# A change to a kernel

A Trainium2 kernel in raw Bass. Each change is traced through the code before it is run; then its result is given, and at the end why.

## The inputs

From the reference program:

~~~python
kernel_name = 'mk_seq_postln_d1_jaxref_r4_5f08f1'
~~~

The reference program's inputs, by name, type and shape:

~~~text
L0_attn_x: float32 [2, 2048, 256]
L0_attn_w_in: float32 [256, 1288]
L0_attn_conv_w: float32 [768, 4]
L0_attn_conv_b: float32 [768]
L0_attn_dt_bias: float32 [8]
L0_attn_a_log: float32 [8]
L0_attn_d_skip: float32 [8]
L0_attn_norm_w: float32 [512]
L0_attn_w_out: float32 [512, 256]
L0_attn_w_fc: float32 [256, 1024]
L0_attn_w_proj: float32 [1024, 256]
L0_ffn_w1_w: float32 [1024, 256]
L0_ffn_w1_s: float32 [1024]
L0_ffn_w2_w: float32 [1024, 256]
L0_ffn_w2_s: float32 [1024]
L0_ffn_h1_w: float32 [1024, 1024]
L0_ffn_h1_s: float32 [1024]
L0_ffn_h2_w: float32 [1024, 1024]
L0_ffn_h2_s: float32 [1024]
L0_ffn_w3_w: float32 [256, 1024]
L0_ffn_w3_s: float32 [256]
~~~

## The kernel

This version passes the check below. Parts that the changes do not touch are left out, as marked.

~~~python
from contextlib import ExitStack
import concourse.bass as bass
from concourse import mybir
F32 = mybir.dt.float32
F32R = mybir.dt.float32r
I32 = mybir.dt.int32
BF16 = mybir.dt.bfloat16
ALU = mybir.AluOpType
ACT = mybir.ActivationFunctionType
AX = mybir.AxisListType
P = 128
TILE = 512
CH = TILE // P
D = 256
KD = D // P
INNER = 512
KI = INNER // P
HEADS = 8
# ... lines 19 to 23 left out
PROJ = 2 * INNER + 2 * P + HEADS
HID = 4 * D
KH = HID // P
EPS_OUT = 1.1920929e-07
# ... lines 28 to 43 stand in the diff
def dve_items(more):
    order = ["yoff0", "ydiag0"]
    order += ["yT0", "yoff1", "ydiag1"] + ["xnT0", "xnT1"] * more + ["wo0"]
    order += ["yT1", "yoff2", "ydiag2", "wo1"] + ["dtv"] * more
    order += ["yT2", "yoff3", "ydiag3", "wo2"]
    return order + ["yT3", "wo3", "hT0", "hT1"]
def hi_items(order):
# ... lines 51 to 57 stand in the diff
TAIL = orders([f"fc{j}" for j in range(3, KH)], [])
ACT_BANKS, DVE_BANKS = 2, 3
assert len(LOOP[0]) % ACT_BANKS == 0 and len(LOOP[1]) % DVE_BANKS == 0
# ... lines 61 to 68 left out
        self.orders = orders
        self.first = [sum(len(o[n]) for o in before) for n in range(3)]
        self.base = [f + len(o) * i for f, o in zip(self.first, orders)]
    def act(self, name):
        return self.base[0] + self.orders[0].index(name)
# ... lines 74 to 84 left out
def post_ln_block(nc, x, w_in, conv_w, conv_b, dt_bias, a_log, d_skip, norm_w, w_out, w_fc, w_proj,
                  w_ffn, s1, s2, sh1, sh2, s3, out, seq_len):
    N = x.shape[0]
    TILES = N // TILE
# ... lines 89 to 96 left out
    w_last = Where(LAST, 0, (HEAD, FIRST) + (LOOP,) * (TILES - 2))
    w_tail = Where(TAIL, 0, (HEAD, FIRST) + (LOOP,) * (TILES - 2) + (LAST,))
    ctx = ExitStack()
    with ctx:
        def sb(name, shape, dt=F32, into=ctx):
            return into.enter_context(nc.sbuf_tensor(name, shape, dt))
        def sem(name):
            return ctx.enter_context(nc.semaphore(name))
# ... lines 105 to 131 left out
        banks = [ctx.enter_context(nc.psum_tensor(f"bank{i}", [P, 512], F32)) for i in range(8)]
        raw = nc.dram_tensor("ffn_raw", (P, FFN_WORDS), F32, kind="Internal").ap()
        x1_dram = nc.dram_tensor("x1_rows", (N, D), F32, kind="Internal").ap()
        ident, ones = sb("ident", [P, P]), sb("ones", [P, P])
        eps = sb("eps", [P, 4])
        lowsum = sb("lowsum", [P, TILES * CHECKS])
        w_in_hi, w_in_lo = sb("w_in_hi", [P, KD, PROJ], F32R), sb("w_in_lo", [P, KD, PROJ], F32R)
# ... lines 139 to 143 left out
        s_masks = sem("masks_ready")
# ... lines 145 to 147 left out
        s_wlo = sem("weight_lo_ready")
# ... lines 149 to 156 left out
        a_ctx = ctx.enter_context(ExitStack())
        A = lambda name, shape, dt=F32: sb(name, shape, dt, a_ctx)
# ... lines 159 to 165 stand in the diff
        w_fc_hi, w_fc_lo = A("w_fc_hi", [P, KD, HID], F32R), A("w_fc_lo", [P, KD, HID], F32R)
        w_pj_hi, w_pj_lo = A("w_pj_hi", [P, KH, D], F32R), A("w_pj_lo", [P, KH, D], F32R)
        conv_w_sb, conv_b_sb = A("conv_w_sb", [P, MC, TAPS]), A("conv_b_sb", [P, MC])
        dt_bias_b, neg_a, dskip_b = A("dt_bias_b", [P, HEADS]), A("neg_a", [P, HEADS]), A("dskip_b", [P, HEADS])
        norm_w_sb, a_log_b = A("norm_w_sb", [P, KI]), A("a_log_b", [P, HEADS])
        x_res = A("x_res", [P, CH, D])
        junk = A("junk", [P, INNER])
        xn = A("xn", [P, CH, D])
        xnT_hi, xnT_lo = A("xnT_hi", [P, KD, TILE], F32R), A("xnT_lo", [P, KD, TILE], F32R)
# ... lines 175 to 181 stand in the diff
        a = a4[:, 0, :]
        dec = A("dec", [P, 3, CH * HEADS])
        stat = A("stat", [P, 9, CH])
# ... lines 185 to 187 left out
        to_l, from_s = A("to_l", [P, HEADS, P], F32R), A("from_s", [P, CH, P], F32R)
        E = A("E", [P, 2, HEADS, P])
        GB = A("GB", [P, 2, 2 * P])
        xt, u, ud, y = (A(n, [P, 2, INNER]) for n in ("xt", "u", "ud", "y"))
        S = A("S", [P, 2, INNER])
# ... lines 193 to 197 left out
        MB = 3
# ... lines 199 to 204 left out
        st_bank = banks[5]
        pj_banks = banks[6:8]
        staged = [(xp[:].rearrange("p m n -> p (m n)")[:, 0:KD * PROJ], w_in_hi, w_in_lo, w_in),
# ... lines 208 to 212 left out
        s_xres = sem("x_kept")
        s_rsx = sem("x_rstd_ready")
# ... lines 215 to 220 stand in the diff
        s_di = sem("dve_item_ready")
        s_dd = sem("dve_item_drained")
# ... lines 223 to 228 stand in the diff
        s_start = sem("halo_and_state_cleared")
        s_own = sem("own_masks_ready")
        s_chi = sem("sum_hi_ready")
        s_clo = sem("sum_lo_ready")
# ... lines 233 to 244 left out
        s_cum = sem("sums_to_chunk_middle_ready")
# ... lines 246 to 255 left out
        s_sum = sem("low_bits_summed")
        s_as = sem("act_step")
# ... lines 258 to 264 stand in the diff
                def load_x(t, at):
                    ge(sp, s_xn, CH * t)
# ... lines 267 to 316 left out
                tile(i, i * ROWS, None, (i - 2) * ROWS, i * PIECE, i * PIECE + PART, None)
                store_x1(TILES - 2, (TILES - 2) * ROWS)
# ... lines 319 to 325 stand in the diff
                sp.wait_ge(s_x1o, 16 * (TILES - 1) + 1)
                sp.dma_start(x_in[:], rows(x1_dram, 0)).then_inc(s_x1i, 16)
                store_x1(TILES - 1, (TILES - 1) * TILE * D)
            @block.tensor
            def _(pe):
                def three(o, hi, lo, rhi, rlo, first, last):
                    pe.matmul(o, lo, rhi, start=first, stop=False, skip_group_check=True)
                    pe.matmul(o, hi, rlo, start=False, stop=False, skip_group_check=True)
                    return pe.matmul(o, hi, rhi, start=False, stop=last, skip_group_check=True)
                def act_item(w, name):
                    pe.wait_ge(s_ad, w.act(name) + 1)
                    return banks[w.act_bank(name)]
                def dve_item(w, name):
                    pe.wait_ge(s_dd, w.dve(name) + 1)
                    return banks[w.dve_bank(name)]
                def dve_drained(w, name):
                    pe.wait_ge(s_dd, w.dve(name) + 1 + DVE_BANKS)
                def turn_xn(w, t):
                    pe.wait_ge(s_xn, CH * t + CH)
                    for k in range(KD):
                        b = dve_item(w, f"xnT{k}")
                        for c in range(CH):
                            last = pe.transpose(b[:, c * P:(c + 1) * P], xn[:, c, k * P:(k + 1) * P], ident[:])
                        last.then_inc(s_di, 1)
                def xbc(w, m):
                    b = act_item(w, f"xbc{m}")
                    cols = slice(INNER + m * P, INNER + (m + 1) * P)
                    for k in range(KD):
                        last = three(b[:], w_in_hi[:, k, cols], w_in_lo[:, k, cols],
# ... lines 355 to 372 stand in the diff
                    tok = slice(c * P, (c + 1) * P)
# ... lines 374 to 385 stand in the diff
                    b = act_item(w, f"xt{c}")
                    pe.wait_ge(s_xc, MC * i + MC - 1)
                    for m in range(KI):
                        last = pe.transpose(b[:, m * P:(m + 1) * P], xc[:, m, tok], ident[:])
                    last.then_inc(s_ai, 1)
                def turn_b(w, i, c):
                    tok = slice(c * P, (c + 1) * P)
# ... lines 393 to 395 left out
                    pe.matmul(b[:, 0:P], xc[:, KI, tok], xc[:, KI + 1, tok], start=True, stop=True,
                              skip_group_check=True).then_inc(s_ai, 1)
                def exponents(w, i, c):
                    for n, name in enumerate(("dlo", "dhi")):
                        b = act_item(w, f"{name}{c}")
# ... lines 401 to 415 stand in the diff
                    pe.wait_ge(s_sup, CH * i + c + 1)
                    pe.matmul(b[:], xc[:, KI + 1, tok], S[:, c % 2, :], start=True, stop=True).then_inc(s_di, 1)
                    b = dve_item(w, f"ydiag{c}")
                    pe.wait_ge(s_EG, CH * i + c + 1)
                    pe.wait_ge(s_u, 3 * (CH * i + c) + 2)
                    for n in range(HEADS):
# ... lines 422 to 427 stand in the diff
                    pe.wait_ge(s_y, CH * i + c + 1)
                    for k in range(KI):
                        last = pe.transpose(b[:, k * P:(k + 1) * P], y[:, c % 2, k * P:(k + 1) * P], ident[:])
                    last.then_inc(s_di, 1)
                def out_rows(w, i, c):
                    b = dve_item(w, f"wo{c}")
                    dve_drained(w, f"yT{c}")
                    for k in range(KI):
                        last = three(b[:, 0:D], yT_hi[:, k, :], yT_lo[:, k, :],
                                     w_out_hi[:, k, :], w_out_lo[:, k, :], k == 0, k == KI - 1)
                    last.then_inc(s_di, 1)
                def turn_h(w):
                    for k in range(KD):
                        b = dve_item(w, f"hT{k}")
                        dve_drained(w, f"wo{CH - 1}")
                        for c in range(CH):
                            last = pe.transpose(b[:, c * P:(c + 1) * P], h[:, c, k * P:(k + 1) * P], ident[:])
                        last.then_inc(s_di, 1)
                def fc(w, j, turned=None):
# ... lines 447 to 449 left out
                    cols = slice(j * P, (j + 1) * P)
                    for k in range(KD):
                        last = three(b[:], w_fc_hi[:, k, cols], w_fc_lo[:, k, cols],
                                     hT_hi[:, k, :], hT_lo[:, k, :], k == 0, k == KD - 1)
                    last.then_inc(s_ai, 1)
                def proj(i, j):
# ... lines 456 to 458 left out
                    for c in range(CH):
                        tok = slice(c * P, (c + 1) * P)
                        o = pj_banks[c // 2][:, (c % 2) * D:(c % 2 + 1) * D]
                        last = three(o, m_hi[:, j % MB, tok], m_lo[:, j % MB, tok], w_pj_hi[:, j, :],
                                     w_pj_lo[:, j, :], j == 0 and c % 2 == 0, j == KH - 1)
                    last.then_inc(s_pj, 1)
                def iteration(w, i, mlp, more):
                    turn_x(w, i, 0)
# ... lines 467 to 473 stand in the diff
                    main(w, i, 0)
                    if mlp:
# ... lines 476 to 495 left out
                    out_rows(w, i, 0)
# ... lines 497 to 504 stand in the diff
                        fc(w, 7)
                    turn_x(w, i, 3)
                    if mlp:
                        proj(i - 1, 6)
                    turn_b(w, i, 3)
                    if more:
                        xbc(w, 4)
                        xbc(w, 0)
# ... lines 513 to 519 stand in the diff
                    main(w, i, 3)
                    if more:
                        xbc(w, 1)
                        xbc(w, 2)
                    out_rows(w, i, 2)
                    if more:
                        xbc(w, 3)
                        xbc(w, 5)
                    turn_y(w, i, 3)
                    if more:
                        z_rows(w, 0)
# ... lines 531 to 537 stand in the diff
                        z_rows(w, 3)
                    fc(w, 0, w)
                    fc(w, 1)
                    fc(w, 2)
# ... lines 542 to 556 stand in the diff
                with pe.Fori(2, TILES - 1) as i:
                    iteration(w_loop(i), i, True, True)
                iteration(w_last, TILES - 1, True, False)
# ... lines 560 to 566 left out
            def _(act):
                LOG_EXP = "natural_log_exp_and_others"
                act.sem_inc(s_ad, ACT_BANKS)
                X_STEPS, DT_STEPS = CH + 1, 2
                C_STEPS, H_STEPS = 2 * CH, CH + 1
                def item(w, name):
                    act.wait_ge(s_ai, w.act(name) + 1)
                    return banks[w.act_bank(name)]
                def hi_part(w, name, dst):
                    act.wait_ge(s_di, w.dve(name) + 1)
                    nc.scalar.activation(dst, banks[w.dve_bank(name)][:], ACT.Copy).then_inc(s_hi, 1)
                def x_rms(step, t):
# ... lines 579 to 583 left out
                    nc.scalar.activation(rsx, lnx, ACT.Exp, scale=-0.5).then_inc(s_rsx, 1)
# ... lines 585 to 587 left out
                def xbc(w, t, m):
                    b = item(w, f"xbc{m}")
                    if m == CONV_ORDER[0]:
                        ge(act, s_halo, t)
# ... lines 592 to 600 stand in the diff
                    step.link(nc.scalar.activation(e_dt, ab_dt, ACT.Exp, scale=-1.0))
                    nc.scalar.activation(ln_dt, e_dt, ACT.Ln, bias=eps[:, 2:3]).then_inc(s_dtl, 1)
                def z_silu(w, t, c):
                    b = item(w, f"z{c}")
                    if c == 0:
                        ge(act, s_y, CH * t)
                    nc.scalar.activation(z_s[:, c, :], b[:], ACT.Silu).then_inc(s_ad, 1)
# ... lines 608 to 612 left out
                def rows(w, i, c):
# ... lines 614 to 616 left out
                    nc.scalar.activation(xt[:, c % 2, :], b[:], ACT.Copy).then_inc(s_ad, 1)
                def scores(w, i, c):
                    b = item(w, f"gb{c}")
                    if c >= 2:
                        act.wait_ge(s_si, CH * i + c - 1)
                        act.wait_ge(s_EG, CH * i + c - 1)
                    nc.scalar.activation(GB[:, c % 2, :], b[:, 0:2 * P], ACT.Copy).then_inc(s_ad, 1)
                def decays(w, i, c):
                    for half, name in enumerate(("dlo", "dhi")):
                        b = item(w, f"{name}{c}")
                        if c >= 2:
                            act.wait_ge(s_di, w.dve(f"ydiag{c - 2}") + 1)
# ... lines 629 to 635 stand in the diff
                def gate_rms(step, w, i, c):
# ... lines 637 to 641 left out
                    nc.scalar.activation(rsy[:, c:c + 1], lny[:, c:c + 1], ACT.Exp, scale=-0.5).then_inc(s_rsy, 1)
# ... lines 643 to 661 left out
                def fc(w, t, j):
# ... lines 663 to 665 left out
                    nc.scalar.activation(m_fc[:, j % 2, :], b[:], ACT.Relu).then_inc(s_ad, 1)
                def fc_square(w, t, j):
                    m = m_fc[:, j % 2, :]
                    act.wait_ge(s_ad, w.act(f"fc{j}") + 1 + ACT_BANKS)
# ... lines 670 to 673 left out
                    nc.scalar.activation(m_hi[:, j % MB, :], m, ACT.Copy).then_inc(s_mh, 1)
                def iteration(w, i, before, more):
                    mlp = before is not None
# ... lines 677 to 679 left out
                    if mlp:
# ... lines 681 to 689 stand in the diff
                    if more:
                        x_rms(step, i + 1)
                    low_sum(i, 0)
                    if mlp:
# ... lines 694 to 713 left out
                    gate_rms(step, w, i, 0)
# ... lines 715 to 722 stand in the diff
                    rows(w, i, 3)
                    if mlp:
# ... lines 725 to 769 left out
                act.preload_act_table_set(LOG_EXP)
# ... lines 771 to 783 stand in the diff
                        softplus(step, w)
                    if j % 2:
# ... lines 786 to 789 left out
                        nc.scalar.activation(flat3(staged[n][1]), staged[n][0], ACT.Copy).then_inc(s_whi, 1)
# ... lines 791 to 795 left out
                act.wait_ge(s_wlo, len(staged))
# ... lines 797 to 808 left out
            def _(pool):
                pool.memset(ident[:], 0.0).then_inc(s_masks, 1)
                pool.memset(ones[:], 1.0).then_inc(s_masks, 1)
# ... lines 812 to 818 stand in the diff
                pool.affine_select(out=tri_le[:], in_=ones[:], compare_op=ALU.is_ge, fill=0.0, base=0,
                                   pattern=[[1, P]], channel_multiplier=-1).then_inc(s_masks, 1)
                pool.affine_select(out=tri_gt[:], in_=ones[:], compare_op=ALU.is_gt, fill=0.0, base=0,
                                   pattern=[[-1, P]], channel_multiplier=1).then_inc(s_masks, 1)
# ... lines 823 to 831 stand in the diff
                    pool.wait_ge(s_wlo, n)
                    pool.wait_ge(s_whi, n + 1)
                    nc.gpsimd.tensor_tensor(flat3(lo), st, flat3(hi).bitcast(F32), ALU.subtract).then_inc(s_wlo, 1)
                bc = lambda ap: ap.unsqueeze(2).broadcast_to([P, HEADS, HDIM])
                heads = lambda ap: ap.rearrange("p (h d) -> p h d", h=HEADS)
                def decay_operands(w, t):
                    pool.wait_ge(s_clo, 2 * t + 2)
                    if w is None:
                        pool.wait_ge(s_own, 4)
                        pool.wait_ge(s_wlo, len(staged))
                    else:
                        pool.wait_ge(s_ai, w.act(f"dhi{CH - 1}") + 1)
                    nc.gpsimd.tensor_tensor(
                        to_l[:], cum_l[:].bitcast(F32).unsqueeze(1).broadcast_to([P, HEADS, P]),
                        own_head[:].unsqueeze(2).broadcast_to([P, HEADS, P]), ALU.mult).then_inc(s_dop, 1)
                    nc.gpsimd.tensor_tensor(
                        from_s[:], cum_s[:].bitcast(F32).unsqueeze(1).broadcast_to([P, CH, P]),
                        own_chunk[:].unsqueeze(2).broadcast_to([P, CH, P]), ALU.mult).then_inc(s_dop, 1)
# ... lines 850 to 853 left out
                def m_lo_part(t, j):
                    pool.wait_ge(s_mh, KH * t + j + 1)
                    nc.gpsimd.tensor_tensor(m_lo[:, j % MB, :], m_fc[:, j % 2, :], m_hi[:, j % MB, :].bitcast(F32),
                                            ALU.subtract).then_inc(s_ml, 1)
                def rows(w, i, c):
                    b = c % 2
                    hs = slice(c * HEADS, (c + 1) * HEADS)
                    pool.wait_ge(s_ad, w.act(f"xt{c}") + 1 + ACT_BANKS)
                    if c >= 2:
                        pool.wait_ge(s_si, CH * i + c - 1)
                    nc.gpsimd.tensor_tensor(heads(u[:, b, :]), heads(xt[:, b, :]), bc(dt[:, hs]),
# ... lines 865 to 871 stand in the diff
                        pool.wait_ge(s_rsy, CH * i + c - 1)
# ... lines 873 to 899 stand in the diff
                        decay_operands(w, i + 1)
# ... lines 901 to 911 left out
            def _(dve):
                dve.sem_inc(s_dd, DVE_BANKS)
# ... lines 914 to 916 left out
                per_chunk = lambda ap: ap.unsqueeze(1).broadcast_to([P, CH, HEADS])
                chunks = lambda ap: ap.rearrange("p (c h) -> p c h", c=CH)
                F_STEPS = MC * (TAPS - 2) + 4
                CM_STEPS = CH + 1
                def item(w, name):
                    dve.wait_ge(s_di, w.dve(name) + 1)
                    return banks[w.dve_bank(name)]
# ... lines 924 to 927 left out
                def norm_x(t):
                    dve.wait_ge(s_rsx, t + 1)
                    for c in range(CH):
                        nc.vector.tensor_scalar(xn[:, c, :], x_in[:, c, :], rsx[:, c:c + 1], None,
                                                ALU.mult).then_inc(s_xn, 1)
# ... lines 933 to 935 left out
                def taps(step, w, t, ms):
                    marks = {}
                    for tap in range(TAPS - 1):
                        for m in ms:
                            if tap == 0:
                                dve.wait_ge(s_ad, w.act(f"xbc{m}") + 1 + ACT_BANKS)
                            else:
                                step.wait(marks[m])
                            ins = nc.vector.scalar_tensor_tensor(out=xc[:, m, :], in0=xp[:, m, tap:tap + TILE],
                                                                 scalar=conv_w_sb[:, m, tap:tap + 1],
                                                                 in1=xc[:, m, :], op0=ALU.mult, op1=ALU.add)
                            if tap == TAPS - 2:
# ... lines 948 to 957 stand in the diff
                    step.link(nc.vector.tensor_tensor(r_dt, e_dt, c_dt, ALU.subtract))
                    step.link(nc.vector.tensor_tensor(l_dt, ln_dt, r_dt, ALU.add))
                    step.link(nc.vector.scalar_tensor_tensor(out=dt, in0=v_dt, scalar=0.0, in1=l_dt,
                                                             op0=ALU.max, op1=ALU.add))
                    nc.vector.tensor_tensor(a4[:].rearrange("p r (c h) -> p r c h", c=CH),
                                            chunks(dt).unsqueeze(1).broadcast_to([P, 4, CH, HEADS]),
                                            neg_a[:].unsqueeze(1).unsqueeze(1).broadcast_to([P, 4, CH, HEADS]),
                                            ALU.mult).then_inc(s_a, 1)
                def sums_lo(t):
                    dve.wait_ge(s_chi, 2 * t + 2)
                    for n, dst in enumerate((cum_l, cum_s)):
                        r = slice(n * 64 + 32, n * 64 + 64)
                        nc.vector.tensor_tensor(dst[r, :], st_bank[r, 0:P], dst[r, :].bitcast(F32),
                                                ALU.subtract).then_inc(s_clo, 1)
                def halo(t):
                    dve.wait_ge(s_cv, MC * t + MC)
                    k = keep[:, bass.ds(t, 1)].unsqueeze(2).broadcast_to([P, MC, HALO])
                    nc.vector.tensor_tensor(xp[:, :, 0:HALO].bitcast(I32), xp[:, :, TILE:].bitcast(I32), k,
# ... lines 976 to 984 stand in the diff
                    dve.wait_ge(s_u, 3 * (CH * i + c) + 3)
                    nc.vector.tensor_tensor(heads(tmp[:]), heads(b[:]),
                                            dec[:, 0, hs].unsqueeze(2).broadcast_to([P, HEADS, HDIM]),
                                            ALU.mult).then_inc(s_dd, 1)
                    b = item(w, f"ydiag{c}")
                    step.link(nc.vector.tensor_tensor(yc, yc, b[:], ALU.add))
                    nc.vector.tensor_tensor(tmp[:], tmp[:], yc, ALU.add).then_inc(s_dd, 1)
# ... lines 992 to 1049 left out
                def iteration(w, i, before, more, norm):
                    mlp = before is not None
# ... lines 1052 to 1077 left out
                    if mlp:
                        m_lo_part(i - 1, 7)
# ... lines 1080 to 1086 stand in the diff
                        taps(step, w, i + 1, (4, 0))
                    yT(w, 2)
# ... lines 1089 to 1114 left out
                dve.wait_ge(s_masks, MASKS)
                nc.vector.reduce_sum(own_head[:], ident[:].rearrange("p (j h) -> p h j", h=HEADS),
                                     AX.X).then_inc(s_own, 1)
                nc.vector.tensor_reduce(own_chunk[:], ident[:].rearrange("p (r c h) -> p c r h", c=CH, h=HEADS),
                                        AX.XY, ALU.add).then_inc(s_own, 1)
# ... lines 1120 to 1125 stand in the diff
                xnT(w)
                dve.wait_ge(s_stage[1], 16)
                dve.wait_ge(s_params, 96)
                for k in range(KI):
                    part = staged[1][0][:, k * D:(k + 1) * D]
                    nc.vector.tensor_scalar(part, part, norm_w_sb[:, k:k + 1], None, ALU.mult).then_inc(s_nw, 1)
                dve.wait_ge(s_wlo, 1)
                nc.vector.memset(xp[:, :, 0:HALO], 0.0).then_inc(s_start, 1)
# ... lines 1134 to 1140 stand in the diff
                dt_and_a(step, 0)
                taps(step, w, 0, (3, 5))
# ... lines 1143 to 1200 left out
        with nc.Block() as block:
# ... lines 1202 to 1226 left out
            def _(pe):
                def act_item(i, n):
                    pe.wait_ge(s_gd, NBA * i + n + 1)
                    return g_bank(n)
                def dve_item(i, n):
                    pe.wait_ge(s_td, NBD * i + KD + n + 1)
                    return t_bank(KD + n)
                def turn(t):
                    pe.wait_ge(s_x1i, 16 * t + 16)
                    for k in range(KD):
                        b = dve_item(t, k - KD)
                        for c in range(CH):
                            last = pe.transpose(b[:, c * P:(c + 1) * P], x1_in[:, c, k * P:(k + 1) * P], ident[:])
                        last.then_inc(s_ti, 1)
                def tile(i, exact, more, first):
                    def two(o, w, hi, lo, first, last, rows_out=False):
                        for n, v in enumerate((lo, hi)):
                            ww, vv = (w, v) if exact else (w.bitcast(F32), v.bitcast(F32))
                            a_, b_ = (vv, ww) if rows_out else (ww, vv)
                            ins = pe.matmul(o, a_, b_, start=first and n == 0, stop=last and n == 1,
                                            skip_group_check=True)
                        return ins
                    pe.wait_ge(s_td, NBD * i + KD + B_DVE_BANKS)
                    for j in range(KH):
                        cols = slice(j * P, (j + 1) * P)
                        for w, b, s in ((w1_sb, act_item(i, j), s_gi), (w2_sb, dve_item(i, j), s_ti)):
                            for k in range(KD):
                                last = two(b[:], w[:, k, cols], x1T_hi[:, k, :], x1T_lo[:, k, :], k == 0, k == KD - 1)
# ... lines 1255 to 1312 left out
                    def item(n):
                        act.wait_ge(s_gi, NBA * i + n + 1)
                        return g_bank(n)
# ... lines 1316 to 1453 left out
~~~

## The check

Each version is built for the chip and then run in the instruction-level simulator with its race detector on. The run must end, and the outputs must be finite and agree with the reference within bounds. A version can fail by a data race, a semaphore race, a deadlock, NaN or inf, wrong values, a read of memory that it has not written, or a refusal by the build. The simulator fills memory that was never written with NaN and refuses most reads of bytes that still belong to an earlier tile.

## Change 1, to the kernel above

~~~diff
--- before.py
+++ after.py
@@ -28,16 +28,16 @@
 EPS_GATE = 1e-05
 EPS_LN = 1e-05
 LOW_BITS = 0xFFF
-FAR = 1e30
+FAR = 3e38
 CONV_ORDER = (4, 0, 1, 2, 3, 5)
 TURN_XN = CH - 2
 def pre_items(c):
     return [f"{n}{c}" for n in ("xt", "gb", "dlo", "dhi")]
 def act_items(mlp, more):
     fcs = lambda *js: [f"fc{j}" for j in js]
-    order = ["xt0", "gb0", "cums", "dlo0", "dhi0"]
+    order = ["xt0", "gb0", "dlo0", "dhi0"]
     order += fcs(3) * mlp + pre_items(1) + fcs(4) * mlp
-    order += fcs(5) * mlp + pre_items(2) + fcs(6) * mlp + ["dt"] * more
+    order += fcs(5) * mlp + pre_items(2) + fcs(6) * mlp
     order += fcs(7) * mlp + ["xt3", "gb3"] + ["xbc4", "xbc0"] * more + ["dlo3", "dhi3"]
     order += ["xbc1", "xbc2", "xbc3", "xbc5", "z0", "z1", "z2", "z3"] * more
     return order + fcs(0, 1, 2)
@@ -51,7 +51,7 @@
     return [n for n in order if "T" in n]
 def orders(act, dve):
     return act, dve, hi_items(dve)
-HEAD = orders(["dt"] + [f"xbc{m}" for m in CONV_ORDER] + [f"z{c}" for c in range(CH)], ["xnT0", "xnT1", "dtv"])
+HEAD = orders([f"xbc{m}" for m in CONV_ORDER] + [f"z{c}" for c in range(CH)], ["xnT0", "xnT1", "dtv"])
 FIRST = orders(act_items(False, True), dve_items(True))
 LOOP = orders(act_items(True, True), dve_items(True))
 LAST = orders(act_items(True, False), dve_items(False))
@@ -159,7 +159,6 @@
         tri_le = A("tri_le", [P, P])
         tri_gt = A("tri_gt", [P, P])
         tri_mid = A("tri_mid", [P, P])
-        ident_b, never = A("ident_b", [P, P], BF16), A("never", [P, P], BF16)
         own_head, own_chunk = A("own_head", [P, HEADS]), A("own_chunk", [P, CH])
         keep = A("keep", [P, TILES], I32)
         w_out_hi, w_out_lo = A("w_out_hi", [P, KI, D], F32R), A("w_out_lo", [P, KI, D], F32R)
@@ -175,7 +174,7 @@
         xp = A("xp", [P, MC, HALO + TILE])
         xc = A("xc", [P, MC, TILE])
         z_s = A("z_s", [P, CH, INNER])
-        dtT = A("dtT", [P, TILE])
+        w_dt = A("w_dt", [P, KD, 2 * HEADS], F32R)
         sm = A("sm", [P, 8, CH * HEADS])
         v_dt, ab_dt, e_dt, ln_dt, c_dt, r_dt, l_dt, dt = (sm[:, i, :] for i in range(8))
         a4 = A("a4", [P, 4, CH * HEADS])
@@ -215,6 +214,7 @@
         s_xn = sem("xn_ready")
         s_xh = sem("x_plus_h_ready")
         s_hst = sem("h_rms_step")
+        s_gm = sem("scores_masked")
         s_EG = sem("decayed_scores_ready")
         s_ai = sem("act_item_ready")
         s_ad = sem("act_item_drained")
@@ -223,6 +223,10 @@
         s_hi = sem("activation_hi_ready")
         s_dtl = sem("dt_log_ready")
         s_a = sem("a_ready")
+        s_dec = sem("chunk_decays_ready")
+        s_tot = sem("chunk_totals_ready")
+        s_vdt = sem("dt_bias_step")
+        s_wdt = sem("dt_weights_ready")
         s_cv = sem("conv_ready")
         s_xc = sem("xc_ready")
         s_halo = sem("halo_kept")
@@ -258,7 +262,7 @@
         s_ds = sem("dve_step")
         def m_split(eng, t, j):
             eng.wait_ge((s_ml, s_mld)[j % 2], KH // 2 * t + j // 2 + 1)
-        MASKS = 16
+        MASKS = 13
         with nc.Block() as block:
             @block.sync
             def _(sp):
@@ -319,7 +323,7 @@
                 for n, v in enumerate((s1, s2, sh1, sh2)):
                     sp.dma_start(scale[:, n, :], v).then_inc(s_par, 16)
                 sp.wait_ge(s_raw, 16 * TILES)
-                sp.wait_ge(s_ai, w_last.act("cums") + 1)
+                sp.wait_ge(s_ai, w_last.act("xt0") + 1)
                 load_ffn(sp, "w1", w1_sb, s_w[0])
                 load_ffn(sp, "w2", w2_sb, s_w[1])
                 sp.wait_ge(s_xn, CH * TILES)
@@ -355,18 +359,15 @@
                                      xnT_hi[:, k, :], xnT_lo[:, k, :], k == 0, k == KD - 1)
                     last.then_inc(s_ai, 1)
                 def dt_rows(w):
-                    b = act_item(w, "dt")
+                    b = dve_item(w, "dtv")
                     dve_drained(w, "xnT1")
-                    cols = slice(PROJ - HEADS, PROJ)
-                    for k in range(KD):
-                        last = three(b[0:HEADS, :], w_in_hi[:, k, cols], w_in_lo[:, k, cols],
-                                     xnT_hi[:, k, :], xnT_lo[:, k, :], k == 0, k == KD - 1)
-                    last.then_inc(s_ai, 1)
-                def turn_dt(w):
-                    b = dve_item(w, "dtv")
-                    pe.wait_ge(s_ad, w.act("dt") + 1 + ACT_BANKS)
                     for c in range(CH):
-                        last = pe.transpose(b[:, c * P:(c + 1) * P], dtT[:, c * P:(c + 1) * P], ident[:])
+                        tok, o = slice(c * P, (c + 1) * P), b[:, c * 2 * HEADS:(c + 1) * 2 * HEADS]
+                        for k in range(KD):
+                            pe.matmul(o, xnT_hi[:, k, tok], w_dt[:, k, :], start=c == 0 and k == 0, stop=False,
+                                      skip_group_check=True)
+                            last = pe.matmul(o[:, 0:HEADS], xnT_lo[:, k, tok], w_dt[:, k, 0:HEADS], start=False,
+                                             stop=c == CH - 1 and k == KD - 1, skip_group_check=True)
                     last.then_inc(s_di, 1)
                 def z_rows(w, c):
                     b = act_item(w, f"z{c}")
@@ -374,12 +375,6 @@
                     for k in range(KD):
                         last = three(b[:], xnT_hi[:, k, tok], xnT_lo[:, k, tok],
                                      w_in_hi[:, k, 0:INNER], w_in_lo[:, k, 0:INNER], k == 0, k == KD - 1)
-                    last.then_inc(s_ai, 1)
-                def sums_of_a(w, i):
-                    b = act_item(w, "cums")
-                    pe.wait_ge(s_a, i + 1)
-                    for n, tri in enumerate((tri_le, tri_gt, ones)):
-                        last = pe.matmul(b[:, n * CH * HEADS:(n + 1) * CH * HEADS], tri[:], a, start=True, stop=True)
                     last.then_inc(s_ai, 1)
                 def turn_x(w, i, c):
                     tok = slice(c * P, (c + 1) * P)
@@ -401,15 +396,16 @@
                         if c == 0 and n == 0:
                             pe.wait_ge(s_dop, 2 * i + 2)
                         src = to_l[:, n * 4:n * 4 + 4, :].rearrange("p h l -> p (h l)")
-                        pe.matmul(b[:], from_s[:, c, :], src, start=True, stop=False)
-                        pe.matmul(b[:].rearrange("p (h l) -> p h l", l=P), ident_b[:],
-                                  never[:].unsqueeze(1).broadcast_to([P, 4, P]), start=False,
-                                  stop=True).then_inc(s_ai, 1)
-                def sums_to_middle(t):
+                        pe.matmul(b[:], from_s[:, c, :], src, start=True, stop=True).then_inc(s_ai, 1)
+                def sums(t):
                     pe.wait_ge(s_a, t + 1)
                     pe.wait_ge(s_sup, CH * t + 1)
                     pe.matmul(st_bank[:, 0:P], a4[:].rearrange("p r n -> p (r n)"), tri_mid[:], start=True,
                               stop=True).then_inc(s_cum, 1)
+                    for n, tri in enumerate((tri_le, tri_gt)):
+                        last = pe.matmul(st_bank[:, P + n * CH * HEADS:P + (n + 1) * CH * HEADS], tri[:], a, start=True,
+                                         stop=True)
+                    last.then_inc(s_cum, 1)
                 def main(w, i, c):
                     tok = slice(c * P, (c + 1) * P)
                     b = dve_item(w, f"yoff{c}")
@@ -422,6 +418,8 @@
                         hs = slice(n * HDIM, (n + 1) * HDIM)
                         last = pe.matmul(b[:, hs], E[:, c % 2, n, :], u[:, c % 2, hs], start=True, stop=True)
                     last.then_inc(s_di, 1)
+                    if c == 0:
+                        pe.wait_ge(s_dec, i + 1)
                     pe.matmul(st_bank[:], GB[:, c % 2, P:2 * P], ud[:, c % 2, :], start=True, stop=True).then_inc(s_si, 1)
                 def turn_y(w, i, c):
                     b = dve_item(w, f"yT{c}")
@@ -467,7 +465,6 @@
                     if mlp:
                         proj(i - 1, 0)
                     turn_b(w, i, 0)
-                    sums_of_a(w, i)
                     exponents(w, i, 0)
                     if mlp:
                         proj(i - 1, 1)
@@ -497,8 +494,6 @@
                     if mlp:
                         fc(w, 6)
                         proj(i - 1, 5)
-                    if more:
-                        dt_rows(w)
                     turn_y(w, i, 1)
                     main(w, i, 2)
                     if mlp:
@@ -513,7 +508,7 @@
                     exponents(w, i, 3)
                     out_rows(w, i, 1)
                     if more:
-                        turn_dt(w)
+                        dt_rows(w)
                     if mlp:
                         proj(i - 1, 7)
                     turn_y(w, i, 2)
@@ -531,7 +526,7 @@
                         z_rows(w, 1)
                     out_rows(w, i, 3)
                     if more:
-                        sums_to_middle(i + 1)
+                        sums(i + 1)
                         z_rows(w, 2)
                     turn_h(w)
                     if more:
@@ -542,15 +537,14 @@
                 pe.wait_ge(s_masks, MASKS)
                 w = w_head
                 turn_xn(w, 0)
+                pe.wait_ge(s_wdt, 2)
+                dt_rows(w)
                 pe.wait_ge(s_wlo, 1)
-                dt_rows(w)
                 for m in CONV_ORDER:
                     xbc(w, m)
-                    if m == CONV_ORDER[0]:
-                        turn_dt(w)
                 for c in range(CH):
                     z_rows(w, c)
-                sums_to_middle(0)
+                sums(0)
                 pe.wait_ge(s_wlo, len(staged))
                 iteration(w_first, 0, False, True)
                 iteration(w_loop(1), 1, True, True)
@@ -592,9 +586,6 @@
                     nc.scalar.activation(xp[:, m, HALO:], b[:], ACT.Copy)
                     nc.scalar.activation(xc[:, m, :], b[:], ACT.Copy,
                                          scale=conv_w_sb[:, m, TAPS - 1:TAPS]).then_inc(s_ad, 1)
-                def dt_copy(w):
-                    b = item(w, "dt")
-                    nc.scalar.activation(dtT[0:HEADS, :], b[0:HEADS, :], ACT.Copy).then_inc(s_ad, 1)
                 def softplus(step, w):
                     act.wait_ge(s_dd, w.dve("dtv") + 1 + DVE_BANKS)
                     step.link(nc.scalar.activation(ab_dt, v_dt, ACT.Abs))
@@ -629,7 +620,7 @@
                         dst = E[:, c % 2, half * 4:half * 4 + 4, :].rearrange("p h l -> p (h l)")
                         nc.scalar.activation(dst, b[:], ACT.Exp).then_inc(s_ad, 1)
                 def sums_hi(t):
-                    act.wait_ge(s_cum, t + 1)
+                    act.wait_ge(s_cum, 2 * t + 1)
                     ge(act, s_dop, 2 * t)
                     for dst, r in ((cum_l, slice(0, P // 2)), (cum_s, slice(P // 2, P))):
                         nc.scalar.activation(dst[r, :], st_bank[r, 0:P], ACT.Copy).then_inc(s_chi, 1)
@@ -681,9 +672,9 @@
                         fc_square(before, i - 1, 2)
                     scores(w, i, 0)
                     act.preload_act_table_set(LOG_EXP)
-                    b = item(w, "cums")
-                    nc.scalar.activation(dec[:].rearrange("p n c -> p (n c)"), b[:, 0:3 * CH * HEADS],
-                                         ACT.Exp).then_inc(s_ad, 1)
+                    act.wait_ge(s_cum, 2 * i + 2)
+                    nc.scalar.activation(dec[:, 0:2, :].rearrange("p n c -> p (n c)"),
+                                         st_bank[:, P:P + 2 * CH * HEADS], ACT.Exp).then_inc(s_dec, 1)
                     decays(w, i, 0)
                     if mlp:
                         h_rms(i - 1, before)
@@ -715,8 +706,6 @@
                     if mlp:
                         fc(w, i - 1, 6)
                         fc_square(w, i - 1, 6)
-                    if more:
-                        dt_copy(w)
                     yT(w, 1)
                     if mlp:
                         fc(w, i - 1, 7)
@@ -771,13 +760,13 @@
                 act.wait_ge(s_masks, MASKS)
                 x_rms(step, 0)
                 act.wait_ge(s_stage[0], 16)
+                staged_dt = staged[0][0].rearrange("p (k n) -> p k n", k=KD)[:, :, PROJ - HEADS:]
+                nc.scalar.activation(w_dt[:, :, 0:HEADS], staged_dt, ACT.Copy).then_inc(s_wdt, 1)
                 nc.scalar.activation(flat3(w_in_hi), staged[0][0], ACT.Copy).then_inc(s_whi, 1)
                 w = w_head
                 xnT(w)
                 act.wait_ge(s_params, 96)
                 nc.scalar.activation(neg_a[:], a_log_b[:], ACT.Exp).then_inc(s_nega, 1)
-                act.wait_ge(s_wlo, 1)
-                dt_copy(w)
                 for j, m in enumerate(CONV_ORDER):
                     xbc(w, 0, m)
                     if j == 3:
@@ -812,7 +801,6 @@
                 for n, v in enumerate((EPS_OUT, EPS_GATE, 1.0, -0.5)):
                     pool.memset(eps[:, n:n + 1], v).then_inc(s_masks, 1)
                 pool.memset(S[:, 0, :], 0.0).then_inc(s_masks, 1)
-                pool.memset(dtT[:], 0.0).then_inc(s_masks, 1)
                 pool.wait_ge(s_masks, 2)
                 pool.affine_select(out=ident[:], in_=ident[:], compare_op=ALU.not_equal, fill=1.0, base=0,
                                    pattern=[[-1, P]], channel_multiplier=1).then_inc(s_masks, 1)
@@ -823,9 +811,7 @@
                 pool.affine_select(out=half, in_=ones[:], compare_op=ALU.is_ge, fill=0.0, base=P // 2 - 1,
                                    pattern=[[0, P]], channel_multiplier=-1).then_inc(s_masks, 1)
                 pool.memset(rsv[:], 0.0).then_inc(s_masks, 1)
-                pool.wait_ge(s_masks, MASKS - 3)
-                nc.gpsimd.tensor_copy(ident_b[:], ident[:]).then_inc(s_masks, 1)
-                nc.gpsimd.tensor_scalar(never[:], tri_le[:], -1.0, FAR, ALU.add, ALU.mult).then_inc(s_masks, 1)
+                pool.wait_ge(s_masks, MASKS - 1)
                 nc.gpsimd.tensor_tensor(tri_mid[:], tri_le[:], half, ALU.subtract).then_inc(s_masks, 1)
                 for n in range(1, len(staged)):
                     st, hi, lo, _ = staged[n]
@@ -865,7 +851,8 @@
                                             ALU.mult).then_inc(s_u, 1)
                     pool.wait_ge(s_u, 3 * (CH * i + c) + 1)
                     if c == 0:
-                        pool.wait_ge(s_ad, w.act("cums") + 1 + ACT_BANKS)
+                        pool.wait_ge(s_dec, i + 1)
+                        nc.gpsimd.tensor_tensor(dec[:, 2, :], dec[:, 0, :], dec[:, 1, :], ALU.mult).then_inc(s_tot, 1)
                     nc.gpsimd.tensor_tensor(heads(ud[:, b, :]), heads(u[:, b, :]), bc(dec[:, 1, hs]),
                                             ALU.mult).then_inc(s_u, 1)
                     if c >= 2:
@@ -873,27 +860,37 @@
                         pool.wait_ge(s_di, w.dve(f"yT{c - 2}") + 1)
                     nc.gpsimd.tensor_tensor(heads(y[:, b, :]), heads(xt[:, b, :]), bc(dskip_b[:]),
                                             ALU.mult).then_inc(s_u, 1)
+                def mask_scores(w, i, c):
+                    pool.wait_ge(s_ad, w.act(f"gb{c}") + 1 + ACT_BANKS)
+                    g = GB[:, c % 2, 0:P]
+                    nc.gpsimd.tensor_tensor(g, g, tri_le[:], ALU.mult).then_inc(s_gm, 1)
                 def decay_state(i, c):
                     b, o = c % 2, 1 - c % 2
                     pool.wait_ge(s_sup, CH * i + c + 1)
+                    if c == 0:
+                        pool.wait_ge(s_tot, i + 1)
                     nc.gpsimd.tensor_tensor(heads(S[:, o, :]), heads(S[:, b, :]),
                                             bc(dec[:, 2, c * HEADS:(c + 1) * HEADS]), ALU.mult).then_inc(s_sdec, 1)
                 def iteration(w, i, mlp, more, norm):
                     rows(w, i, 0)
+                    mask_scores(w, i, 0)
                     if mlp:
                         m_lo_part(i - 1, 2)
                     decay_state(i, 0)
                     rows(w, i, 1)
+                    mask_scores(w, i, 1)
                     if mlp:
                         m_lo_part(i - 1, 4)
                     decay_state(i, 1)
                     if norm:
                         x1_rstd(i - 2)
                     rows(w, i, 2)
+                    mask_scores(w, i, 2)
                     if mlp:
                         m_lo_part(i - 1, 6)
                     decay_state(i, 2)
                     rows(w, i, 3)
+                    mask_scores(w, i, 3)
                     decay_state(i, 3)
                     m_lo_part(i, 0)
                     if more:
@@ -948,10 +945,12 @@
                                 ins.then_inc(s_cv, 1)
                             else:
                                 marks[m] = step.mark(ins)
-                def bias_dt(w):
-                    b = item(w, "dtv")
-                    nc.vector.tensor_tensor(chunks(v_dt), b[:].rearrange("p (c n) -> p c n", c=CH)[:, :, 0:HEADS],
-                                            per_chunk(dt_bias_b[:]), ALU.add).then_inc(s_dd, 1)
+                def bias_dt(w, t):
+                    b = item(w, "dtv")[:, 0:CH * 2 * HEADS].rearrange("p (c n) -> p c n", c=CH)
+                    nc.vector.tensor_tensor(chunks(v_dt), b[:, :, HEADS:], per_chunk(dt_bias_b[:]),
+                                            ALU.add).then_inc(s_vdt, 1)
+                    dve.wait_ge(s_vdt, t + 1)
+                    nc.vector.tensor_tensor(chunks(v_dt), b[:, :, 0:HEADS], chunks(v_dt), ALU.add).then_inc(s_dd, 1)
                 def dt_and_a(step, t):
                     dve.wait_ge(s_dtl, t + 1)
                     step.link(nc.vector.tensor_scalar(c_dt, e_dt, 1.0, -1.0, ALU.add, ALU.add))
@@ -976,9 +975,11 @@
                                             ALU.bitwise_and).then_inc(s_halo, 1)
                 def scores(w, i, c):
                     dve.wait_ge(s_ad, w.act(f"dhi{c}") + 1 + ACT_BANKS)
+                    dve.wait_ge(s_gm, CH * i + c + 1)
                     e = E[:, c % 2, :, :]
-                    nc.vector.tensor_tensor(e, e, GB[:, c % 2, 0:P].unsqueeze(1).broadcast_to([P, HEADS, P]),
-                                            ALU.mult).then_inc(s_EG, 1)
+                    nc.vector.scalar_tensor_tensor(out=e, in0=e, scalar=FAR,
+                                                   in1=GB[:, c % 2, 0:P].unsqueeze(1).broadcast_to([P, HEADS, P]),
+                                                   op0=ALU.min, op1=ALU.mult).then_inc(s_EG, 1)
                 def main(step, w, i, c):
                     yc, hs = y[:, c % 2, :], slice(c * HEADS, (c + 1) * HEADS)
                     b = item(w, f"yoff{c}")
@@ -1080,7 +1081,7 @@
                     scores(w, i, 3)
                     add_out(w, i, 1)
                     if more:
-                        bias_dt(w)
+                        bias_dt(w, i + 1)
                     low_bits(i, 2)
                     low_bits(i, 3)
                     if more:
@@ -1120,6 +1121,10 @@
                 nc.vector.memset(cum_l[P // 2:P, :].bitcast(F32), -1.0).then_inc(s_own, 1)
                 nc.vector.memset(cum_s[0:P // 2, :].bitcast(F32), 1.0).then_inc(s_own, 1)
                 w = w_head
+                dve.wait_ge(s_wdt, 1)
+                staged_dt = staged[0][0].rearrange("p (k n) -> p k n", k=KD)[:, :, PROJ - HEADS:]
+                nc.vector.tensor_tensor(w_dt[:, :, HEADS:], staged_dt, w_dt[:, :, 0:HEADS].bitcast(F32),
+                                        ALU.subtract).then_inc(s_wdt, 1)
                 dve.wait_ge(s_whi, 1)
                 nc.vector.tensor_tensor(flat3(w_in_lo), staged[0][0], flat3(w_in_hi).bitcast(F32),
                                         ALU.subtract).then_inc(s_wlo, 1)
@@ -1134,7 +1139,7 @@
                 dve.wait_ge(s_nega, 1)
                 nc.vector.tensor_scalar(neg_a[:], neg_a[:], -1.0, None, ALU.mult).then_inc(s_nega, 1)
                 dve.wait_ge(s_start, 2 + TILES // SEQ_TILES)
-                bias_dt(w)
+                bias_dt(w, 0)
                 taps(step, w, 0, (4, 0))
                 taps(step, w, 0, (1, 2))
                 dve.wait_ge(s_nega, 2)
~~~

### Trace

1. The hunks, in order.
   - Names: `FAR` goes from 1e30 to 3e38. "cums" and "dt" leave the ACT item lists. `ident_b`, `never` and `dtT` go, and `w_dt` [P, 2, 16] F32R comes.
   - Semaphores: `s_gm`, `s_dec`, `s_tot`, `s_vdt` and `s_wdt` are new. `MASKS` goes from 16 to 13. SP's wait moves from "cums" to "xt0".
   - PE: `dt_rows` writes the "dtv" bank. `sums` writes `st_bank` (bank 5), columns 0:128 and 128:192, with two `s_cum` increments. `exponents` loses its mask matmul. `main` waits on `s_dec`.
   - ACT: `dt_copy` goes. `sums_hi` waits for `2 * t + 1`. `dec` rows 0 and 1 come from `st_bank`. `w_dt` hi is written.
   - Pool: fewer masks, `dec` row 2 by product, `mask_scores`.
   - DVE: two-step `bias_dt`, a min/mult in `scores`, `w_dt` lo.

2. Item order. HEAD drops from 11 to 10 ACT items. LOOP drops from 36 to 34, still even, so the assert holds. PE asks for xt0, gb0, dlo0, dhi0 in the new list's order. The DVE list keeps "dtv" after "wo1", and PE calls `out_rows(w, i, 1)`, then `dt_rows`, then `turn_y(w, i, 2)`. The orders agree.

3. Masks. The remaining increments are ident and ones 2, eps 4, S 1, ident select 1, three selects, rsv 1, which makes 12; `tri_mid` makes 13. `MASKS - 1` = 12 holds `tri_mid` until `tri_le` and `half` have landed. The count is right.

4. Does PE read `w_dt` before it is written? ACT writes columns 0:8 after `s_stage[0]` and raises `s_wdt` to 1. DVE waits for 1, writes 8:16 and raises it to 2. PE waits `s_wdt, 2`. Both halves are written as F32R. The removed ACT wait on `s_wlo` also guarded `xp`, which `staged[0]` aliases, against ACT's `xbc`. PE still waits `s_wlo, 1` before the first xbc matmul, and ACT waits for that item, so the guard survives through PE.

5. The "dtv" bank. For c=0, k=0 the start flag clears the bank's bits; every later column group begins with its bits clear and overwrites, as the Trainium skill's PSUM page describes. Columns 0:8 of each 16 collect hi·hi plus lo·hi, and 8:16 collect hi·lo. `bias_dt` adds 8:16 plus bias, waits `s_vdt, t + 1`, then adds 0:8. Each instruction has one PSUM input, and only the second raises `s_dd`. The sum is complete.

6. Can unmasked exponents reach the output? E may overflow to inf where l < s. `tri_le` is 1 where l >= s, so `mask_scores` leaves GB zero there. DVE takes min(E, 3e38), finite in fp32, and multiplies by 0, giving 0. `s_gm` at `CH * i + c + 1` orders Pool's write ahead of that read. ACT's next write of the same GB slot waits on `s_EG`. Inf ends at the min.

7. Does `mask_scores` create a cycle? `rows(c)` for c >= 2 waits on `s_rsy` of chunk c-2 and on yT(c-2), and `scores(c)` now waits behind it. DVE would have to finish `main(c-2)` before `scores(c)`. For c=3 the printed DVE text has `scores(w, i, 3)` next to `add_out(w, i, 1)`; the placing of scores(2) is left out. No printed line closes a cycle.

8. `dec`. tri_le gives the inclusive prefix and tri_gt the strict suffix, so the product of their exponentials is exp(total), as the ones matmul gave. Pool writes row 2 after `s_dec, i + 1`, and `decay_state` waits `s_tot, i + 1`. ACT's overwrite of rows 0 and 1 follows `sums(i)`, which PE issues after turn_y(3) waited on `s_y` and after `s_sup`, so earlier readers are done. SP's wait on xt0 of the last tile still follows every w_in matmul, since matmuls complete in order.

9. Bank 5, first trip. `sums(0)` issues the tri_mid matmul into `st_bank[:, 0:P]` with `.then_inc(s_cum, 1)`, then two more matmuls into `st_bank[:, P + ...]`, and the last raises `s_cum` to 2. `sums_hi(0)` waits `act.wait_ge(s_cum, 2 * t + 1)`, that is 1, and reads `st_bank[r, 0:P]`. Is the read separated from matmuls two and three? PE has no wait between them. In the head PE issues all z rows before `sums(0)`, so no z item covers them; the `s_wlo` wait after it orders nothing from PE to ACT.

10. The bytes differ (columns 0:128 against 128:192), but the bank and all four quadrants are the same. The PSUM page says a TensorE write and a ScalarE read of one bank × quadrant at once raise a collision, even at disjoint columns. A middle trip, t=2, waits for 5 while the tail brings 6. There PE issues `z_rows(w, 2)` after `sums`, and whether ACT takes that item first is in lines left out. The head has no such cover in print; ACT's call site is left out too, but the threshold itself permits the overlap.

11. A second exposure on bank 5: ACT's `dec` read waits only for `s_cum, 2 * i + 2`. DVE's `sums_lo` reads the same bank after `s_chi`. The first PE wait on `s_dop` is in `exponents`, after gb0, and in the first tile ACT's gb0 item does not depend on `s_clo`. Two readers can meet in one bank, which the same page also lists as a collision.
   The following `main` write is safe: PE waits `s_dec`, and `s_dop` covers `sums_lo`.

12. Weighing. Items, masks, weights, dt sums, masked scores and decays close. What stays open is bank 5: `sums_hi` released one increment early while PE still writes the bank, then the unordered ACT and DVE reads. No printed wait separates either pair. The bytes are disjoint, so a byte-level detector would let them through; a bank-level one would stop at the first tile. The forecast is a PSUM bank conflict, with considerable doubt.

Verdict before the run: it fails with a data race (chance of passing: 46 in 100).

### Result

The version failed with a data race.

~~~text
PsumBankConflict: PSUM bank conflict (core 0): Activation READ(bank5) and the earlier PE WRITE(bank5) both use PSUM bank 5, partitions 0-31, and nothing orders them: the earlier instruction is PE instruction #87 and engine Activation is only synchronized with PE instructions through #85.
Prior Instruction I-286 :  PE Matmult out=[dt.float32@bank5_set+160:[[512, 128], [1, 32]]] in=[dt.float32@a4_set:[[128, 128], [1, 32]], dt.float32@tri_gt_set:[[128, 128], [1, 128]]] start_tensor_calc=True stop_tensor_calc=True tile_size=(128, 128) tile_position=(0, 0)  update:S[sums_to_chunk_middle_ready]++1
Current Instruction I-2349 : ACT Activation wait:S[sums_to_chunk_middle_ready]>=1 out=[dt.float32r@cum_l_set:[[128, 64], [1, 128]]] in=[dt.float32@bank5_set:[[512, 64], [1, 128]], 0, 1, 0] func=ActivationFunctionType.Copy  update:S[sum_hi_ready]++1
~~~

## Trying a fix

Steps 9 and 10 found this: I-2349 is `sums_hi`, released at `s_cum` 1 and synchronized through PE #85, while I-286, the `tri_gt` matmul at bank5+160, is #87. The threshold must count both increments; step 11's ACT and DVE reads also need `s_clo` between them.

~~~diff
--- before.py
+++ after.py
@@ -621,5 +621,5 @@
                         nc.scalar.activation(dst, b[:], ACT.Exp).then_inc(s_ad, 1)
                 def sums_hi(t):
-                    act.wait_ge(s_cum, 2 * t + 1)
+                    act.wait_ge(s_cum, 2 * t + 2)
                     ge(act, s_dop, 2 * t)
                     for dst, r in ((cum_l, slice(0, P // 2)), (cum_s, slice(P // 2, P))):
@@ -674,4 +674,5 @@
                     act.preload_act_table_set(LOG_EXP)
                     act.wait_ge(s_cum, 2 * i + 2)
+                    act.wait_ge(s_clo, 2 * i + 2)
                     nc.scalar.activation(dec[:, 0:2, :].rearrange("p n c -> p (n c)"),
                                          st_bank[:, P:P + 2 * CH * HEADS], ACT.Exp).then_inc(s_dec, 1)
~~~

`sums` raises `s_cum` twice, so 2 * t + 2 puts all its matmuls before the ACT read. `s_clo` puts both DVE reads before the `dec` read. No cycle should follow: `decays(w, i, 0)`, directly after it, already needs `s_dop` and hence `s_clo`, and `decay_operands` does not need the new `dec`. The remaining risk is a hidden fault in the masking or in left-out waits, which keeps some doubt. Chance of passing: 84 in 100.

The patched version produced NaN or inf.

~~~text
NonfiniteError: dt.float32@bank0_set:[[512, 128], [1, 512]]_acted has 22901 nonfinite elements, 34.94415283203125%
~~~

### A second try, on top of the first

The `PsumBankConflict` no longer shows; a fault that it hid does. The message names bank0 as an activation's operand, 128 by 512, with 22901 of 65536 results nonfinite after the function. `decays` applies `ACT.Exp` to such a whole bank. Change 1 dropped the mask matmul with `never` from `exponents`, so where l < s the exponent is a positive sum of decays, and past about 88 its exponential exceeds fp32. Step 6 let that inf live until DVE's `FAR` min, but the check already refuses it at the activation. The exponent itself must be bounded. Where l >= s it is at most zero, so min(x, 0) = -relu(-x) keeps it, and `mask_scores` zeroes the rest. ACT can supply this without restoring the mask matmul, with a semaphore between its two instructions.

~~~diff
--- before.py
+++ after.py
@@ -216,4 +216,5 @@
         s_hst = sem("h_rms_step")
         s_gm = sem("scores_masked")
+        s_cap = sem("exponents_capped")
         s_EG = sem("decayed_scores_ready")
         s_ai = sem("act_item_ready")
@@ -619,5 +620,7 @@
                             act.wait_ge(s_di, w.dve(f"ydiag{c - 2}") + 1)
                         dst = E[:, c % 2, half * 4:half * 4 + 4, :].rearrange("p h l -> p (h l)")
-                        nc.scalar.activation(dst, b[:], ACT.Exp).then_inc(s_ad, 1)
+                        nc.scalar.activation(dst, b[:], ACT.Relu, scale=-1.0).then_inc(s_cap, 1)
+                        act.wait_ge(s_cap, 2 * (CH * i + c) + half + 1)
+                        nc.scalar.activation(dst, dst, ACT.Exp, scale=-1.0).then_inc(s_ad, 1)
                 def sums_hi(t):
                     act.wait_ge(s_cum, 2 * t + 2)
~~~

Each exponential now lies between 0 and 1, so the overflow cannot recur, and GB's zeros still remove the entries with l < s. `s_cap` rises twice a chunk, eight times a tile, which matches its wait. `s_ad` is raised by the second instruction, after the bank has been read. The new risks are one more semaphore and more waits computed from `i`; later steps, such as the new dt sums, may still hide a fault. Chance of passing: 80 in 100.

The patched version passed the check.

The run confirms both faults gone: the bank conflict after the first try, the overflow after the second. No chip ran the patched version. The threshold that counts both increments cures the first, and the cap before `ACT.Exp` cures the second. The cap adds one ACT instruction per half, with a wait between the two. DVE's `FAR` min now has nothing to cap. No run tested the added `s_clo` wait alone, so its need is not proven.

## Why change 1 failed

The first fault is decided by the PSUM page of the Trainium skill: two engines' accesses to one bank × quadrant must be ordered, even at disjoint columns. In the earlier kernel one matmul wrote bank 5 before the increment, and the other sums went to an ACT bank.

The second rule comes from the check: a nonfinite result of an activation is refused where it arises, even if a later instruction would remove it. Before the change, `never` added (`tri_le` - 1) · 1e30 to the exponents. Where l < s, `ACT.Exp` therefore saw a huge negative number and gave 0. A mask applied to `GB` afterwards, with the min, protects the product but not the exponential. By step 6's arithmetic the entry would still end as 0, so the second message shows an overflow that this check refuses and not a wrong output.

A chip is exposed to the first fault too: the page measured collisions and wrong reads even at disjoint columns. Whether these short matmuls overlap the read in time was not run.

The trace in hindsight. The forecast was right. Step 9 decided it, and step 10 supplied the bank × quadrant rule; the first message confirms both for the head, t = 0. The doubt about a byte-level detector is settled: for two engines in PSUM the checker works by bank and quadrant.

Step 6 missed the second fault. Its arithmetic leads to 0 after the min, but "Inf ends at the min" is too late for this check, which stops at the activation. Step 12 therefore closed the masked scores too soon. One more sentence of step 6 is too wide: ACT's `scores` waits on `s_EG` only under `if c >= 2`. For chunks 0 and 1 of the next tile the order comes through PE, which waits on `s_EG` in `main` before it issues the next gb item. This bears on neither fault.

The loop case in step 10 rests on left-out ACT lines, and step 7's ordering on the left-out placing of `scores` for chunk 2; the patched version ran to its end without a deadlock. Step 11's `dec` read against DVE's `sums_lo` was never reported. The patched version guards it with `s_clo`, and whether other waits would have ordered the pair depends on left-out lines.

To carry over. When a change adds further matmuls into a PSUM bank and quadrant that another engine reads, check that a semaphore threshold or another wait orders every one of them against the read, even where the columns are disjoint. When it moves a mask from before an exponential to after it, check that the unmasked exponent cannot overflow.
